# A change to a kernel

A Trainium2 kernel in raw Bass. Each change is traced through the code before it is run; then its result is given, and at the end why.

## The inputs

From the reference program:

~~~python
kernel_name = 'mk_adj_preln_d1_adj_256_1eaeac'
_drawn_inputs = setup_inputs
def setup_inputs(seed: int = 0):
    np.random.seed(seed)
    _w = jnp.asarray
    def _rec_inputs():
        import jax
        import jax.numpy as jnp
        _gk = jax.random.key(seed)
        x = -0.0005207 + 1.001 * jax.random.normal(jax.random.fold_in(_gk, 1), (8, 2048, 256), jnp.float32)
        _w = (1.0 + jnp.arange(2048, dtype=jnp.float32)) ** -0.5
        _w = _w / _w.mean()
        _pij = jnp.clip(0.00390625 * _w[:, None] * _w[None, :], 0.0, 1.0)
        _a = jax.random.uniform(jax.random.fold_in(_gk, 2), (8, 2048, 2048)) < _pij
        adj = _a.astype(jnp.int32)
        return x, adj
    x, adj = _rec_inputs()
    def _L0_gnn_setup():
        import jax, jax.numpy as jnp
        import numpy as np
        B, N, D = (8, 1024, 256)
        H, HO = (4, 64)
        T = 5
        NEG = -1000000000.0
        EPS = 1e-06
        key = jax.random.key(seed)
        ks = jax.random.split(key, 6)
        nodes_embed = jax.random.normal(ks[0], (B, N, D), dtype=jnp.float32)
        node_adj = jax.random.randint(ks[1], (B, N, N), 0, T + 1)
        W = jax.random.normal(ks[2], (H, D, HO), dtype=jnp.float32) * (1.0 / np.sqrt(D))
        a_src = jax.random.normal(ks[3], (H, T, HO), dtype=jnp.float32) * 0.1
        a_dst = jax.random.normal(ks[4], (H, T, HO), dtype=jnp.float32) * 0.1
        bias = jnp.zeros((H, HO), dtype=jnp.float32)
        ln_gamma = jnp.ones((H, HO), dtype=jnp.float32)
        ln_beta = jnp.zeros((H, HO), dtype=jnp.float32)
        return {'nodes_embed': nodes_embed, 'node_adj': node_adj, 'W': W, 'a_src': a_src, 'a_dst': a_dst, 'bias': bias, 'ln_gamma': ln_gamma, 'ln_beta': ln_beta}
    _L0_gnn_all = _L0_gnn_setup()
    _L0_gnn_in = {k: v for k, v in _L0_gnn_all.items() if k in ('W', 'a_src', 'a_dst', 'bias', 'ln_gamma', 'ln_beta', )}
    del _L0_gnn_all
    return {
        "x": x,
        "adj": adj,
        "L0_gnn_W": _L0_gnn_in["W"],
        "L0_gnn_a_src": _L0_gnn_in["a_src"],
        "L0_gnn_a_dst": _L0_gnn_in["a_dst"],
        "L0_gnn_bias": _L0_gnn_in["bias"],
        "L0_gnn_ln_gamma": _L0_gnn_in["ln_gamma"],
        "L0_gnn_ln_beta": _L0_gnn_in["ln_beta"],
    }
def setup_inputs(seed=0):
    import zlib
    import numpy as np
    out = dict(_drawn_inputs(seed))
    spreads = {'L0_gnn_bias': (0.0, 0.1), 'L0_gnn_ln_gamma': (1.0, 0.2), 'L0_gnn_ln_beta': (0.0, 0.1)}
    factors = {}
    for name, (base, spread) in spreads.items():
        noise = np.random.default_rng([zlib.crc32(name.encode()), seed]).standard_normal(out[name].shape)
        drawn = base * np.exp(spread * noise) if base else spread * noise
        out[name] = jnp.asarray(drawn.astype(out[name].dtype))
    for name, factor in factors.items():
        out[name] = (out[name] * factor).astype(out[name].dtype)
    return out
~~~

## The kernel

This version passes the check below. Parts that the changes do not touch are left out, as marked.

~~~python
from contextlib import ExitStack
import concourse.bass as bass
from concourse import mybir
P = 128
HEADS, HEAD_DIM, TYPES = 4, 64, 5
DIM = HEADS * HEAD_DIM
KC = DIM // P
AUG = HEAD_DIM + 1
PROJ = 2 * HEADS * TYPES
SRC, DST = 0, HEADS * TYPES
GCOLS = HEADS * 4 * AUG
UNIT_TILES = 4
UNIT = UNIT_TILES * P
# ... lines 14 to 17 left out
START = 24
def done(n):
    return n + START + 1
def freed(n, depth):
    return n + START + 1 - depth
def wait_apart(engine, semaphore, value, passed):
    engine.wait_ge(semaphore, value)
    engine.sem_inc(passed, 1)
# ... lines 26 to 31 stand in the diff
AX = mybir.AxisListType
def build(nc, x, adj, W, a_src, a_dst, bias, gamma, beta, out):
    batches, nodes, _ = x.shape
    tiles = nodes // P
    all_tiles = batches * tiles
    units = all_tiles // UNIT_TILES
    batch_units = tiles // UNIT_TILES
# ... lines 39 to 42 left out
    h_dram = nc.dram_tensor("h_rows", (batches * nodes, HEADS * AUG), F32).ap()
    uv_dram = nc.dram_tensor("uv_rows", (batches * nodes, GCOLS), F16).ap()
    score_dram = nc.dram_tensor("score_rows", (batches * nodes, PROJ), F32).ap()
    scoreT_dram = nc.dram_tensor("score_cols", (PROJ, batches * nodes), F32).ap()
    hsum_dram = nc.dram_tensor("h_sum", (batches, 2 * HEADS * AUG), F16).ap()
    keep = ExitStack()
    with keep:
        def sb(stack, name, shape, dt):
            return stack.enter_context(nc.sbuf_tensor(name, shape, dt))
        def ps(stack, name, shape, dt):
            return stack.enter_context(nc.psum_tensor(name, shape, dt))
# ... lines 54 to 59 stand in the diff
        beta_b = sb(keep, "beta_b", [P, DIM], F32)
        rho = sb(keep, "rho", [P, all_tiles, HEADS], F32)
        neg_d = sb(keep, "neg_d", [P, batches * HEADS * tiles], F32)
        eps = sb(keep, "eps", [P, 2], F32)
        extremes = sb(keep, "extremes", [P, 3, HEADS], F32)
        degree = sb(keep, "degree", [P, all_tiles + 8], F32)
        sum_aa = sb(keep, "sum_aa", [P, 2 * UNIT_TILES], F32)
        verdict = sb(keep, "verdict", [P, 1], I32)
        edge = [sb(keep, f"edge{i}", [P, tiles * P], I32) for i in (0, 1)]
        a_row = [sb(keep, f"a_row{i}", [P, tiles, P], BF16) for i in (0, 1)]
        edge_loaded = [sem(keep, f"edge_loaded{i}") for i in (0, 1)]
        cast_done, a_turned = sem(keep, "cast_done"), sem(keep, "a_turned")
        uv0 = sb(keep, "uv0", [P, tiles, HEADS, 4 * AUG], F16)
        casts = (edge, a_row, edge_loaded, cast_done, a_turned)
        with ExitStack() as early:
            wx = sb(early, "wx", [P, KC, DIM + PROJ], F32)
# ... lines 76 to 94 stand in the diff
        a_t = sb(s, "a_t", [P, HEADS // 2, PROJ], F32)
        w_t = sb(s, "w_t", [P, HEADS // 2, KC, P], F32)
        w_ps = ps(s, "w_ps", [P, HEADS // 2, KC, P], F32)
        v_ps = ps(s, "v_ps", [P, KC, 256], F32)
# ... lines 99 to 102 left out
        with nc.Block() as block:
            @block.sync
            def _(sp):
                for h in range(HEADS):
                    sp.dma_start(wx[:, :, h * HEAD_DIM:(h + 1) * HEAD_DIM],
                                 W[h].rearrange("(k p) e -> p k e", p=P)).then_inc(loaded, 16)
# ... lines 109 to 112 left out
                for first, a in ((SRC, a_src), (DST, a_dst)):
                    for h in range(HEADS):
                        row, col = (h % 2) * HEAD_DIM, first + h * TYPES
                        with nc.allow_non_contiguous_dma(reason="1280 numbers, once"):
                            sp.dma_start(a_t[row:row + HEAD_DIM, h // 2, col:col + TYPES],
                                         a[h].rearrange("t e -> e t")).then_inc(a_loaded, 16)
                for row, to in ((bias, bias_b), (gamma, gamma_b), (beta, beta_b)):
                    flat = row.rearrange("h e -> (h e)").rearrange("(o n) -> o n", o=1)
                    sp.dma_start(to[:, :], flat.to_broadcast([P, DIM])).then_inc(broadcast, 16)
                sp.wait_ge(broadcast, 48)
            @block.gpsimd
            def _(pool):
                nc.gpsimd.memset(a_t[:], 0.0).then_inc(a_clear, 1)
                nc.gpsimd.memset(eps[:, 0:1], LN_EPS)
# ... lines 127 to 132 stand in the diff
                for ident in (ident16, ident32):
                    nc.gpsimd.affine_select(out=ident[:], in_=ident[:], compare_op=ALU.not_equal,
                                            fill=1.0, base=0, pattern=[[-1, P]],
                                            channel_multiplier=1).then_inc(made, 1)
            @block.tensor
            def _(pe):
                pe.wait_ge(loaded, 16 * HEADS)
                pe.wait_ge(made, 3)
                for pair in range(HEADS // 2):
# ... lines 142 to 162 left out
def rows_block(nc, sb, ps, sem, batches, tiles, groups, x_rows, adj_rows, wx, ident32, rho, neg_d,
# ... lines 164 to 170 left out
    edge, a_row, edge_loaded, cast_done, a_turned = casts
    WHOLES = 8
    with ExitStack() as s:
# ... lines 174 to 185 left out
        hsum = sb(s, "hsum", [1, 2, HEADS * AUG], F16)
# ... lines 187 to 195 left out
        stats_done, mv_done, dev_done = sem(s, "stats_done"), sem(s, "mv_done"), sem(s, "dev_done")
# ... lines 197 to 207 left out
        sum_stored, passed = sem(s, "sum_stored"), sem(s, "passed")
# ... lines 209 to 211 left out
        def at(b):
# ... lines 213 to 230 left out
        with nc.Block() as block:
# ... lines 232 to 309 left out
            def _(act):
                def take_deviation(b):
                    act.wait_ge(mv_done, done(b))
                    act.wait_ge(rstd_done, freed(b, 1))
                    nc.scalar.activation(deviation[:], mean_var[:, :, 1], ACT.Sqrt,
                                         bias=eps[:, 0:1]).then_inc(dev_done, 1)
# ... lines 316 to 422 left out
            def _(dve):
# ... lines 424 to 466 left out
                def make_uv(b, q, t):
# ... lines 468 to 471 left out
                    dve.wait_ge(lo_done, freed(tiles * b + t, WHOLES))
# ... lines 473 to 488 left out
                def take_sum(b):
                    dve.wait_ge(sum_made, done(b))
                    dve.wait_ge(sum_stored, 16 * (b + START))
                    nc.vector.tensor_copy(heads_of(hsum[:, 0, :])[:, :, 0:HEAD_DIM],
                                          heads_of(sum_ps[0:1, 0:DIM])).then_inc(max_done, 1)
                def take_sum_lo(b):
                    dve.wait_ge(max_done, done(3 * b + 1))
                    nc.vector.tensor_tensor(heads_of(hsum[:, 1, :])[:, :, 0:HEAD_DIM],
                                            heads_of(sum_ps[0:1, 0:DIM]),
                                            heads_of(hsum[:, 0, :])[:, :, 0:HEAD_DIM],
                                            ALU.subtract).then_inc(sum_copied, 1)
                def take_batch_max(b, q):
                    dve.wait_ge(e_copied, done(tiles * b + tiles - 1))
                    dve.wait_ge(max_done, done(3 * b - 1))
                    wait_apart(dve, pair_max_done, done(pairs * b + pairs - 1), passed)
# ... lines 504 to 562 left out
def load_edge_tile(sp, adj_rows, edge, edge_loaded, m, slot):
    sp.dma_start(edge[slot][:], adj_rows[bass.ds(m * P, P), :]).then_inc(edge_loaded[slot], 16)
def cast_edge_tile(nc, act, edge, a_row, edge_loaded, degree, cast_done, m, slot):
    act.wait_ge(edge_loaded[slot], 16 * done(m // 2))
# ... lines 567 to 620 stand in the diff
                                             sem(s, "gamma_done"))
        y_based, y_done = sem(s, "y_based"), sem(s, "y_done")
        def over(t, n=HEAD_DIM):
            return t.unsqueeze(2).to_broadcast([P, UNIT_TILES, n])
        def row_of_head(row, h):
            cols = row[:, h * HEAD_DIM:(h + 1) * HEAD_DIM]
            return cols.unsqueeze(1).to_broadcast([P, UNIT_TILES, HEAD_DIM])
# ... lines 628 to 652 stand in the diff
                def add_to_y(g, i):
                    h, q = i % HEADS, i // HEADS % 2
                    pool.wait_ge(scale_done, done(g))
                    nc.gpsimd.tensor_tensor(scaled[:], scaled[:], row_of_head(gamma_b, h), ALU.mult
                                            ).then_inc(gamma_done, 1)
                    pool.wait_ge(gamma_done, done(g))
                    if h == 0:
                        pool.wait_ge(y_based, done(g // HEADS))
# ... lines 661 to 667 stand in the diff
                    if not first:
                        add_to_y(g - 1, i - 1)
                for i in range(body):
# ... lines 671 to 676 left out
            def _(sp):
                def load_scores(unit, h):
                    row = SRC + h * TYPES
                    cols = bass.ds(unit % units * UNIT, UNIT)
                    sp.dma_start(s_row[:, h, :], scoreT_dram[row:row + 1, cols].to_broadcast([P, UNIT])
                                 ).then_inc(s_loaded[h], 16)
# ... lines 683 to 691 stand in the diff
                    sp.dma_start(uv[q][:, part * UNIT_TILES:(part + 1) * UNIT_TILES, :, :].rearrange(
                        "p t h c -> p t (h c)"),
                        rows.rearrange("(t p) c -> p t c", p=P)).then_inc(uv_loaded, 16)
                def unit_rows(dram, k):
                    return dram[bass.ds(k * UNIT, UNIT), :].rearrange("(t p) d -> p t d", p=P)
                def store(k, q):
                    sp.wait_ge(y_done, done(HEADS * k + HEADS - 1))
                    sp.dma_start(unit_rows(out_rows, k), y[q][:]).then_inc(y_stored[q], 16)
                def unit(k, u, first):
                    q = u % 2
                    sp.wait_ge(m_made, done(2 * (k // batch_units * tiles) - 1))
                    wait_apart(sp, uv_loaded, 16 * (2 * (k + batch_units) + START), passed)
                    load_uv(k + batch_units, 1 - u // batch_units, u % batch_units)
                    load_sums(k + batch_units, 1 - u // batch_units, u % batch_units)
                    sp.wait_ge(h_used, freed(HEADS * k, HEADS + 1))
                    sp.dma_start(h_own[q][:], unit_rows(h_dram, k)).then_inc(own_loaded[q], 16)
                    sp.wait_ge(y_stored[q], 16 * (k // 2 + START))
# ... lines 709 to 715 stand in the diff
                                       (h + CAST_AHEAD + 1) % 2)
                        if h == 3 and not first:
# ... lines 718 to 723 stand in the diff
                for m in range(4, CAST_AHEAD + 1):
                    sp.wait_ge(cast_done, done(m - 2))
                    load_edge_tile(sp, adj_rows, edge, edge_loaded, m, m % 2)
                for u in range(2 * batch_units):
                    unit(u, u, u == 0)
                if batches > 2:
                    with sp.Fori(1, batches // 2) as i:
# ... lines 731 to 736 stand in the diff
            def _(act):
                def cast(m, slot):
                    act.wait_ge(a_turned, freed(2 * m + 1, 4))
# ... lines 740 to 764 stand in the diff
                        act.wait_ge(s_loaded[h], 16 * done(p // HEADS))
                        act.wait_ge(unit_ready, done(p // HEADS))
                    act.wait_ge(masks_done, freed(chunks * p + c, chunks))
                    for j in range(4):
                        col = h * tiles + 4 * c + j
                        last = nc.scalar.activation(step[slot][:, j, :], s_row[:, h, :], ACT.Sign,
                                                    scale=-1.0, bias=neg_now[parity][:, col:col + 1])
                    last.then_inc(step_done, 1)
                def take_products(p, h, pair):
                    act.wait_ge(m_made, done(2 * p + pair))
                    if pair == 0:
                        act.wait_ge(folded, freed(p, 2))
                    nc.scalar.activation(seg[h % 2][:, 2 * pair:2 * pair + 2, :],
                                         m_ps[pair][:, :, 0:4 * AUG], ACT.Copy).then_inc(m_copied, 1)
                def head_deviation(g):
                    act.wait_ge(var_done, done(g))
                    nc.scalar.activation(stat[:, 2, :], stat[:, 1, :], ACT.Sqrt, bias=eps[:, 1:2],
# ... lines 782 to 804 stand in the diff
                    if m < 2:
# ... lines 806 to 816 stand in the diff
                    turn(i, i, i < 2, False)
                if passes > 2 * body:
                    with act.Fori(1, passes // body - 1) as r:
# ... lines 820 to 826 left out
            def _(pe):
                def transpose(m, i, half):
                    if half == 0:
                        pe.wait_ge(cast_done, done(m))
                    pe.wait_ge(at_done, freed(2 * m + half, 2))
                    for j in range(half_tiles):
# ... lines 833 to 869 stand in the diff
                        last.then_inc(chunk_used, 1)
# ... lines 871 to 892 stand in the diff
                                transpose(p + T_AHEAD, i + T_AHEAD, c // 2)
            @block.vector
            def _(dve):
                def prepare_unit(k, parity):
                    now = neg_d[:, bass.ds(k % units // batch_units * (HEADS * tiles), HEADS * tiles)]
                    nc.vector.tensor_copy(neg_now[parity][:], now).then_inc(unit_ready, 1)
                STEPS = 6
                def own(g, steps):
# ... lines 901 to 908 stand in the diff
                    rows = rho[:, bass.ds(g // HEADS * UNIT_TILES, UNIT_TILES), i % HEADS]
                    nc.vector.tensor_tensor(num[:], both[:, :, 0:AUG], over(rows, AUG), ALU.mult
# ... lines 911 to 918 stand in the diff
                    own(g, 3)
                    dve.wait_ge(scale_done, done(g - 2))
                    nc.vector.tensor_tensor(o[i % 2][:], num[:, :, 0:HEAD_DIM], over(rden[:]), ALU.mult
                                            ).then_inc(fin_step, 1)
                def add_bias(g, i):
                    own(g, 4)
                    nc.vector.tensor_tensor(o[i % 2][:], o[i % 2][:], row_of_head(bias_b, i % HEADS),
                                            ALU.add).then_inc(fin_step, 1)
                def relu_add_h(g, i):
                    h, parity = i % HEADS, i // HEADS % 2
                    own(g, 5)
                    if h == 0:
                        dve.wait_ge(own_loaded[parity], 16 * (2 * (g // body) + 2 + START))
                    nc.vector.scalar_tensor_tensor(
                        out=o[i % 2][:], in0=o[i % 2][:], scalar=0.0,
                        in1=h_own[parity][:, :, h * AUG:h * AUG + HEAD_DIM],
                        op0=ALU.max, op1=ALU.add).then_inc(h_used, 1)
                def head_sum(g, i):
                    dve.wait_ge(h_used, done(g))
                    nc.vector.tensor_reduce(stat[:, 0, :], o[i % 2][:], axis=AX.X, op=ALU.add
                                            ).then_inc(fin_step, 1)
                def centre(g, i):
                    own(g, 6)
                    nc.vector.scalar_tensor_tensor(out=o[i % 2][:], in0=over(stat[:, 0, :]),
                                                   scalar=1.0 / HEAD_DIM, in1=o[i % 2][:],
                                                   op0=ALU.mult, op1=ALU.subtract).then_inc(centred, 1)
                def variance(g):
                    dve.wait_ge(squared, done(g))
                    nc.vector.tensor_reduce(stat[:, 1, :], sq[:], axis=AX.X, op=ALU.add
                                            ).then_inc(var_done, 1)
                def invert_deviation(g):
                    dve.wait_ge(dev_done, done(g))
                    nc.vector.reciprocal(stat[:, 3, :], stat[:, 2, :]).then_inc(rstd_done, 1)
                def scale(g, i):
                    dve.wait_ge(rstd_done, done(g))
                    dve.wait_ge(y_done, done(g - 1))
                    nc.vector.scalar_tensor_tensor(out=scaled[:], in0=o[i % 2][:], scalar=-1.0,
                                                   in1=over(stat[:, 3, :]), op0=ALU.mult,
                                                   op1=ALU.mult).then_inc(scale_done, 1)
                def mask_free(p, c):
                    if c < chunks - 1:
                        dve.wait_ge(chunk_used, freed((chunks - 1) * p + c, 2 * (chunks - 1)))
                    else:
                        dve.wait_ge(m_made, freed(2 * p + 1, 4))
                by_dve = [c for c in range(chunks) if c not in by_act]
                def above_tile(p, i, j):
                    h, parity = i % HEADS, i // HEADS % 2
                    if j == 0:
                        dve.wait_ge(s_loaded[h], 16 * done(p // HEADS))
                    one = nc.vector.tensor_scalar(
                        above[by_dve.index(j // 4)][:, j % 4, :], s_row[:, h, :],
                        neg_now[parity][:, h * tiles + j:h * tiles + j + 1], ALL_BITS,
                        ALU.is_gt, ALU.mult)
                    if j % 4 == 3:
                        one.then_inc(above_done, 1)
                def mask_chunk(p, i, c):
                    mask_free(p, c)
                    if c in by_act:
                        slot = by_act.index(c)
                        dve.wait_ge(step_done, done(len(by_act) * p + slot))
                        bits = step[slot]
                    else:
                        slot = by_dve.index(c)
                        dve.wait_ge(above_done, done(len(by_dve) * p + slot))
                        bits = above[slot]
                    cols = slice(4 * c, 4 * c + 4)
# ... lines 985 to 995 stand in the diff
                    if h == 2:
                        prepare_unit(k + 1, 1 - parity)
                    if h == 0:
                        dve.wait_ge(at_done, done(2 * (UNIT_TILES * k + UNIT_TILES - 1) + 1))
                        nc.vector.tensor_tensor(sum_aa[:], sum_aa[:], squares[parity][:], ALU.add)
# ... lines 1001 to 1028 stand in the diff
                    divide(g, ig)
                    above_tile(p, i, 10)
                    add_bias(g, ig)
                    above_tile(p, i, 11)
# ... lines 1033 to 1042 stand in the diff
                    fold_parts(g, i)
                    variance(g - 1)
                    times_rho(g, i)
                    add_v_part(g)
# ... lines 1047 to 1049 left out
                    head_sum(g, i)
                    invert_deviation(g - 1)
                    centre(g, i)
# ... lines 1053 to 1060 stand in the diff
                    turn(i, i, i > 2)
                with dve.Fori(1, passes // body) as r:
                    for i in range(body):
# ... lines 1064 to 1069 left out
def verdict_block(nc, sb, ps, sem, all_tiles, extremes, degree, sum_aa, verdict):
    with ExitStack() as s:
        sums = sb(s, "sums", [P, 2], F32)
# ... lines 1073 to 1077 left out
        with nc.Block() as block:
            @block.vector
            def _(dve):
                nc.vector.tensor_reduce(sums[:, 0:1], degree[:, 0:all_tiles], axis=AX.X, op=ALU.add)
                nc.vector.tensor_reduce(sums[:, 1:2], sum_aa[:], axis=AX.X, op=ALU.add).then_inc(summed, 1)
# ... lines 1083 to 1087 left out
                nc.vector.scalar_tensor_tensor(
                    out=good[:, 4, :], in0=total[:, 0:1].to_broadcast([P, HEADS]),
                    scalar=EDGE_ROOT * EDGE_ROOT, in1=total[:, 1:2].to_broadcast([P, HEADS]),
                    op0=ALU.mult, op1=ALU.is_equal).then_inc(step, 1)
# ... lines 1092 to 1103 left out
def general_block(nc, sb, ps, sem, batches, tiles, all_tiles, x_rows, adj_rows, out_rows, h_dram,
                  score_dram, scoreT_dram, ident32, bias_b, gamma_b, beta_b, eps, verdict):
    span = tiles * P
    with ExitStack() as s:
# ... lines 1108 to 1128 left out
        head_done, var_done, dev_done = sem(s, "g_head_done"), sem(s, "g_var_done"), sem(s, "g_dev_done")
        y_done, y_stored, chain = sem(s, "g_y_done"), sem(s, "g_y_stored"), sem(s, "g_chain")
# ... lines 1131 to 1135 left out
        with nc.Block() as block:
            @block.sync
            def _(sp):
                wrong = sp.value_load(verdict[0:1, 0:1], min_val=0, max_val=1)
                with sp.If(wrong > 0):
                    for one in (head_done, product_done):
                        sp.sem_inc(one, 1)
                    sp.sem_inc(y_stored, 16)
                    with sp.Fori(0, all_tiles) as n:
# ... lines 1145 to 1147 left out
                        for to, row in ((edge, adj_rows), (source, score_dram), (x_own, x_rows)):
                            sp.dma_start(to[:], row[rows, :]).then_inc(own_loaded, 16)
                        sp.dma_start(by_head(h_own), h_dram[rows, :].rearrange(
                            "p (h e) -> p h e", h=HEADS)[:, :, 0:HEAD_DIM]).then_inc(own_loaded, 16)
                        for h in range(HEADS):
                            sp.wait_ge(head_done, HEADS * n + h + 1)
                            first = DST + h * TYPES
# ... lines 1155 to 1166 left out
            def _(act):
                wrong = act.value_load(verdict[0:1, 0:1], min_val=0, max_val=1)
                with act.If(wrong > 0):
                    with act.Fori(0, all_tiles) as n:
                        for h in range(HEADS):
# ... lines 1172 to 1175 left out
                            for quarter in range(tiles // 4):
                                cols = slice(4 * quarter, 4 * quarter + 4)
# ... lines 1178 to 1280 left out
~~~

## The check

Each version is built for the chip and then run in the instruction-level simulator with its race detector on. The run must end, and the outputs must be finite and agree with the reference within bounds. A version can fail by a data race, a semaphore race, a deadlock, NaN or inf, wrong values, a read of memory that it has not written, or a refusal by the build. The simulator fills memory that was never written with NaN and refuses most reads of bytes that still belong to an earlier tile. The race detector takes semaphore waits and drains, with what follows from them, as order. Queue order serves between TensorE's matmuls and transposes, except in the row-tile case below; on another engine it does not order a compute instruction's write after an earlier compute instruction's read, whatever the distance. It also counts as data races, when nothing orders them, two engines on one PSUM bank and 32-partition quadrant, reads included; two matmuls from different row tiles of one tiling mode into one bank and quadrant; and two Pool instructions in which different Q7 cores both read or both write the same 16 partitions, the cores being counted from each operand's start partition. A wait on an engine's compute instruction covers its earlier compute instructions. Most reads of SBUF or PSUM bytes last written under another tensor's name are refused, padding included.

## Change 1, to the kernel above

~~~diff
--- before.py
+++ after.py
@@ -26,6 +26,7 @@
 F32, F16, BF16, I32 = mybir.dt.float32, mybir.dt.float16, mybir.dt.bfloat16, mybir.dt.int32
 F8, I8, U8 = mybir.dt.float8e4, mybir.dt.int8, mybir.dt.uint8
 EDGE_ROOT = 8.0
+NONE_AT_ALL = 2.0 ** -60
 ALL_BITS = 255.0
 ALU = mybir.AluOpType
 ACT = mybir.ActivationFunctionType
@@ -54,6 +55,7 @@
         def sem(stack, name):
             return stack.enter_context(nc.semaphore(name))
         ident16 = sb(keep, "ident16", [P, P], BF16)
+        eps_row = sb(keep, "eps_row", [1, P], BF16)
         ident32 = sb(keep, "ident32", [P, P], F32)
         bias_b = sb(keep, "bias_b", [P, DIM], F32)
         gamma_b = sb(keep, "gamma_b", [P, DIM], F32)
@@ -76,19 +78,19 @@
             xt = [sb(early, f"xt{q}", [P, tiles, DIM], F32) for q in (0, 1)]
             stats = sb(early, "stats", [P, tiles, 6], F32)
             x_loaded = [sem(early, f"x_loaded{q}") for q in (0, 1)]
-            setup_block(nc, sb, ps, sem, W, a_src, a_dst, bias, gamma, beta, wx, ident16, ident32,
+            setup_block(nc, sb, ps, sem, W, a_src, a_dst, bias, gamma, beta, wx, ident16, eps_row, ident32,
                         bias_b, gamma_b, beta_b, eps, extremes, sum_aa, x_rows, xt, x_loaded,
                         stats)
             rows_block(nc, sb, ps, sem, batches, tiles, groups, x_rows, adj_rows, wx, ident32, rho,
                        neg_d, eps, extremes, h_dram, uv_dram, score_dram, scoreT_dram, hsum_dram,
                        xt, stats, x_loaded, degree, casts, uv0)
         edges_block(nc, sb, ps, sem, batches, tiles, units, batch_units, x_rows, adj_rows, out_rows,
-                    h_dram, uv_dram, scoreT_dram, hsum_dram, ident16, bias_b, gamma_b, beta_b,
+                    h_dram, uv_dram, scoreT_dram, hsum_dram, ident16, eps_row, bias_b, gamma_b, beta_b,
                     rho, neg_d, eps, degree, sum_aa, casts, uv0)
         verdict_block(nc, sb, ps, sem, all_tiles, extremes, degree, sum_aa, verdict)
         general_block(nc, sb, ps, sem, batches, tiles, all_tiles, x_rows, adj_rows, out_rows, h_dram,
                       score_dram, scoreT_dram, ident32, bias_b, gamma_b, beta_b, eps, verdict)
-def setup_block(nc, sb, ps, sem, W, a_src, a_dst, bias, gamma, beta, wx, ident16, ident32,
+def setup_block(nc, sb, ps, sem, W, a_src, a_dst, bias, gamma, beta, wx, ident16, eps_row, ident32,
                 bias_b, gamma_b, beta_b, eps, extremes, sum_aa, x_rows, xt, x_loaded, stats):
     tiles = xt[0].shape[1]
     with ExitStack() as s:
@@ -127,6 +129,7 @@
                 nc.gpsimd.memset(eps[:, 1:2], HEAD_EPS)
                 nc.gpsimd.memset(extremes[:], 0.0)
                 nc.gpsimd.memset(sum_aa[:], 0.0)
+                nc.gpsimd.memset(eps_row[:], NONE_AT_ALL)
                 nc.gpsimd.memset(ident16[:], 0.0)
                 nc.gpsimd.memset(ident32[:], 0.0).then_inc(made, 1)
                 pool.wait_ge(made, 1)
@@ -567,54 +570,49 @@
     nc.scalar.activation(a_row[slot][:].rearrange("p t c -> p (t c)"), edge[slot][:], ACT.Copy,
                          accum_out=degree[:, bass.ds(m, 1)]).then_inc(cast_done, 1)
 def edges_block(nc, sb, ps, sem, batches, tiles, units, batch_units, x_rows, adj_rows, out_rows,
-                h_dram, uv_dram, scoreT_dram, hsum_dram, ident16, bias_b, gamma_b, beta_b,
+                h_dram, uv_dram, scoreT_dram, hsum_dram, ident16, eps_row, bias_b, gamma_b, beta_b,
                 rho, neg_d, eps, degree, sum_aa, casts, uv0):
     all_tiles = UNIT_TILES * units
     passes = all_tiles
     chunks = tiles // 4
-    by_act = (1, 3)
-    T_AHEAD, AV_AHEAD, CAST_AHEAD = 5, 3, 6
+    by_act = (0, 1, 3)
+    T_AHEAD, CAST_AHEAD = 5, 6
     half_tiles = tiles // 2
     body = 2 * UNIT_TILES
     edge, a_row, edge_loaded, cast_done, a_turned = casts
     with ExitStack() as s:
         at = [sb(s, f"at{i}", [P, tiles, UNIT], U8) for i in (0, 1)]
         mask = [sb(s, f"mask{i}", [P, tiles, UNIT], U8) for i in (0, 1)]
+        other = [sb(s, f"other{i}", [P, tiles, UNIT], U8) for i in (0, 1)]
         step = [sb(s, f"step{i}", [P, 4, UNIT], I8) for i in range(len(by_act))]
         above = [sb(s, f"above{i}", [P, 4, UNIT], U8) for i in range(chunks - len(by_act))]
         uv = [uv0, sb(s, "uv1", [P, tiles, HEADS, 4 * AUG], F16)]
-        hsum = sb(s, "hsum_b", [P, 2 * 2 * HEADS * AUG], F16)
+        hsum = sb(s, "hsum_b", [1, 2, HEADS, 2, 2, AUG], F16)
         s_row = sb(s, "s_row", [P, HEADS, UNIT], F32)
         h_own = [sb(s, f"h_own{i}", [P, UNIT_TILES, HEADS * AUG], F32) for i in (0, 1)]
         y = [sb(s, f"y{i}", [P, UNIT_TILES, DIM], F32) for i in (0, 1)]
         seg = [sb(s, f"seg{i}", [P, UNIT_TILES, 4 * AUG], F32) for i in (0, 1)]
-        av = [sb(s, f"av{i}", [P, UNIT_TILES, HEADS, AUG], F32) for i in (0, 1)]
         both = sb(s, "both", [P, UNIT_TILES, 2 * AUG], F32)
         num = sb(s, "num", [P, UNIT_TILES, AUG], F32)
-        v_part = sb(s, "v_part", [P, UNIT_TILES, AUG], F32)
         rden = sb(s, "rden", [P, UNIT_TILES], F32)
         o = [sb(s, f"o{i}", [P, UNIT_TILES, HEAD_DIM], F32) for i in (0, 1)]
         sq = sb(s, "sq", [P, UNIT_TILES, HEAD_DIM], F32)
         stat = sb(s, "stat", [P, 4, UNIT_TILES], F32)
         squares = [sb(s, f"squares{i}", [P, 2 * UNIT_TILES], F32) for i in (0, 1)]
         neg_now = [sb(s, f"neg_now{i}", [P, HEADS * tiles], F32) for i in (0, 1)]
-        neg_degree = [sb(s, f"neg_degree{i}", [P, 1], F32) for i in (0, 1)]
-        lone = [sb(s, f"lone{i}", [P, P], BF16) for i in (0, 1)]
         scaled = sb(s, "scaled", [P, UNIT_TILES, HEAD_DIM], F32)
         m_ps = [ps(s, f"m_ps{i}", [P, 2, 512], F32) for i in (0, 1)]
         a_ps = [ps(s, f"a_ps{i}", [P, half_tiles, P], BF16) for i in (0, 1)]
-        av_ps = [ps(s, f"av_ps{i}", [P, 512], F32) for i in (0, 1)]
         own_loaded = [sem(s, f"own_loaded{i}") for i in (0, 1)]
         s_loaded = [sem(s, f"s_loaded{h}") for h in range(HEADS)]
         y_stored = [sem(s, f"y_stored{i}") for i in (0, 1)]
         uv_loaded, passed, pe_passed = sem(s, "uv_loaded"), sem(s, "passed"), sem(s, "pe_passed")
-        at_done, unit_ready, degree_done = (sem(s, "at_done"), sem(s, "unit_ready"),
-                                            sem(s, "degree_done"))
-        lone_done, av_made, av_copied = sem(s, "lone_done"), sem(s, "av_made"), sem(s, "av_copied")
+        at_done, unit_ready = sem(s, "at_done"), sem(s, "unit_ready")
         step_done, masks_done = sem(s, "step_done"), sem(s, "masks_done")
+        others_done, sums_clear = sem(s, "others_done"), sem(s, "sums_clear")
         above_done = sem(s, "above_done")
         m_made, chunk_used, m_copied = sem(s, "m_made"), sem(s, "chunk_used"), sem(s, "m_copied")
-        fin_step, folded, av_used = sem(s, "fin_step"), sem(s, "folded"), sem(s, "av_used")
+        fin_step, folded = sem(s, "fin_step"), sem(s, "folded")
         h_used, centred, squared = sem(s, "h_used"), sem(s, "centred"), sem(s, "squared")
         var_done, dev_done = sem(s, "var_done"), sem(s, "dev_done")
         rstd_done, scale_done, gamma_done = (sem(s, "rstd_done"), sem(s, "scale_done"),
@@ -628,25 +626,18 @@
         with nc.Block() as block:
             @block.gpsimd
             def _(pool):
-                for one in (at_done, unit_ready, degree_done, lone_done, av_made,
-                            av_copied, step_done, above_done, masks_done, m_made, chunk_used, m_copied, folded,
-                            av_used, h_used, centred, squared, var_done, dev_done, y_based, y_done,
+                for one in (at_done, unit_ready, step_done, above_done, masks_done, others_done, m_made,
+                            chunk_used, m_copied, folded, h_used, centred, squared, var_done, dev_done, y_based, y_done,
                             rstd_done, scale_done, gamma_done):
                     pool.sem_inc(one, START)
                 for one in (*own_loaded, *s_loaded, *y_stored, uv_loaded):
                     pool.sem_inc(one, 16 * START)
+                nc.gpsimd.memset(hsum[:], 0.0).then_inc(sums_clear, 1)
                 def add_beta(k, q):
                     pool.wait_ge(own_loaded[q], 16 * (2 * (k // 2) + 2 + START))
                     nc.gpsimd.tensor_tensor(y[q][:], y[q][:],
                                             beta_b[:].unsqueeze(1).to_broadcast([P, UNIT_TILES, DIM]),
                                             ALU.add).then_inc(y_based, 1)
-                def take_v_part(g, i):
-                    h, q = i % HEADS, i // HEADS % 2
-                    if h == 0:
-                        pool.wait_ge(av_copied, done(g + UNIT_TILES - 1))
-                    pool.wait_ge(folded, done(g))
-                    nc.gpsimd.tensor_tensor(v_part[:], av[q][:, :, h, :], both[:, :, AUG:2 * AUG],
-                                            ALU.subtract).then_inc(av_used, 1)
                 def square(g, i):
                     pool.wait_ge(centred, done(g))
                     nc.gpsimd.tensor_tensor(sq[:], o[i % 2][:], o[i % 2][:], ALU.mult).then_inc(squared, 1)
@@ -661,7 +652,6 @@
                     cols = y[q][:, :, h * HEAD_DIM:(h + 1) * HEAD_DIM]
                     nc.gpsimd.tensor_tensor(cols, cols, scaled[:], ALU.add).then_inc(y_done, 1)
                 def turn(g, i, first):
-                    take_v_part(g, i)
                     if i % HEADS == 0:
                         add_beta(g // HEADS, i // HEADS % 2)
                     square(g, i)
@@ -683,9 +673,9 @@
                 def load_sums(g, q, part):
                     width = 2 * HEADS * AUG // batch_units
                     row = hsum_dram[bass.ds(g // batch_units % batches, 1), part * width:(part + 1) * width]
-                    first = (q * batch_units + part) * width
-                    sp.dma_start(hsum[:, first:first + width], row.to_broadcast([P, width])
-                                 ).then_inc(uv_loaded, 16)
+                    two = 2 * (part % 2)
+                    sp.dma_start(hsum[:, q, two:two + 2, 1, part // 2, :],
+                                 row.rearrange("o (h e) -> o h e", e=AUG)).then_inc(uv_loaded, 16)
                 def load_uv(g, q, part):
                     at = (g - batch_units) % (units - batch_units) + batch_units
                     rows = uv_dram[bass.ds(at * UNIT, UNIT), :]
@@ -709,7 +699,7 @@
                     sp.dma_start(y[q][:], unit_rows(x_rows, k)).then_inc(own_loaded[q], 16)
                     for h in range(HEADS):
                         p = HEADS * k + h
-                        wait_apart(sp, masks_done, done(chunks * p - 1), passed)
+                        wait_apart(sp, others_done, done(chunks * p - 1), passed)
                         load_scores(k + (h + 3) // HEADS, (h + 3) % HEADS)
                         sp.wait_ge(cast_done, done(p + CAST_AHEAD - 1))
                         load_edge_tile(sp, adj_rows, edge, edge_loaded, (p + CAST_AHEAD + 1) % all_tiles,
@@ -718,6 +708,7 @@
                             store(k - 1, 1 - q)
                 for h in range(3):
                     load_scores(0, h)
+                sp.wait_ge(sums_clear, 1)
                 for part in range(batch_units):
                     load_sums(0, 0, part)
                     sp.sem_inc(uv_loaded, 16)
@@ -731,6 +722,7 @@
                         for u in range(2 * batch_units):
                             unit(2 * batch_units * i + u, u, False)
                 store(units - 1, 1)
+                sp.wait_ge(uv_loaded, 16 * (2 * (units + batch_units) + START))
                 for q in (0, 1):
                     sp.wait_ge(y_stored[q], 16 * (START + units // 2))
             @block.scalar
@@ -740,25 +732,13 @@
                     cast_edge_tile(nc, act, edge, a_row, edge_loaded, degree, cast_done, m, slot)
                 def take_at(m, parity, it, half):
                     if it == 0 and half == 0:
-                        act.wait_ge(masks_done, freed(chunks * m, chunks * HEADS + 1))
+                        act.wait_ge(others_done, freed(chunks * m, chunks * HEADS + 1))
                     act.wait_ge(a_turned, done(2 * m + half))
                     nc.scalar.activation(
                         at[parity][:, half_tiles * half:half_tiles * (half + 1), it * P:(it + 1) * P],
                         a_ps[half][:], ACT.Square, scale=EDGE_ROOT,
                         accum_out=squares[parity][:, 2 * it + half:2 * it + half + 1]
                     ).then_inc(at_done, 1)
-                def mark_lone(n, slot):
-                    act.wait_ge(degree_done, done(n))
-                    act.wait_ge(av_made, freed(n, 2))
-                    nc.scalar.activation(lone[slot][:], ident16[:], ACT.Relu, bias=neg_degree[slot][:]
-                                         ).then_inc(lone_done, 1)
-                def take_av(n, parity, it):
-                    if it == 0:
-                        act.wait_ge(av_used, freed(n, HEADS + 1))
-                    act.wait_ge(av_made, done(n))
-                    nc.scalar.activation(av[parity][:, it, :, :].rearrange("p h e -> p (h e)"),
-                                         av_ps[it % 2][:, 0:HEADS * AUG], ACT.Copy
-                                         ).then_inc(av_copied, 1)
                 def compare(p, parity, h, c):
                     slot = by_act.index(c)
                     if slot == 0:
@@ -782,23 +762,21 @@
                                          scale=1.0 / HEAD_DIM).then_inc(dev_done, 1)
                 def turn(p, i, first, last):
                     h = i % HEADS
-                    m, n = i + T_AHEAD, i + AV_AHEAD
+                    m = i + T_AHEAD
                     ahead = (p + 1, (i + 1) // HEADS % 2, (i + 1) % HEADS)
                     if not last:
                         compare(*ahead, by_act[0])
                     cast(p + CAST_AHEAD, (i + CAST_AHEAD) % 2)
                     take_products(p, h, 0)
-                    take_av(p + AV_AHEAD, n // UNIT_TILES % 2, n % UNIT_TILES)
-                    mark_lone(p + AV_AHEAD + 1, (n + 1) % 2)
+                    if not last:
+                        compare(*ahead, by_act[1])
                     if not first:
                         head_deviation(p - 2)
+                    take_at(p + T_AHEAD, m // UNIT_TILES % 2, m % UNIT_TILES, 0)
                     if not last:
-                        compare(*ahead, by_act[1])
-                    take_at(p + T_AHEAD, m // UNIT_TILES % 2, m % UNIT_TILES, 0)
+                        compare(*ahead, by_act[2])
                     take_products(p, h, 1)
                     take_at(p + T_AHEAD, m // UNIT_TILES % 2, m % UNIT_TILES, 1)
-                for n in (0, 1):
-                    mark_lone(n, n)
                 for m in range(UNIT_TILES):
                     for half in (0, 1):
                         take_at(m, 0, m, half)
@@ -806,11 +784,8 @@
                         cast(m + 2, m % 2)
                 for c in by_act:
                     compare(0, 0, 0, c)
-                for n in range(AV_AHEAD):
-                    take_av(n, 0, n)
-                    if n + 2 <= AV_AHEAD:
-                        mark_lone(n + 2, n % 2)
-                        cast(n + 4, n % 2)
+                for m in (4, 5):
+                    cast(m, m % 2)
                 for half in (0, 1):
                     take_at(4, 1, 0, half)
                 for i in range(body):
@@ -833,37 +808,24 @@
                         last = nc.tensor.transpose(a_ps[half][:, j, :],
                                                    a_row[i % 2][:, half_tiles * half + j, :], ident16[:])
                     last.then_inc(a_turned, 1)
-                def multiply_a(n, i, q, c):
-                    parity, it = i // UNIT_TILES % 2, i % UNIT_TILES
-                    out = av_ps[it % 2][:, 0:HEADS * AUG]
-                    if c == 0:
-                        pe.wait_ge(av_copied, freed(n, 2))
-                        wait_apart(pe, at_done, done(2 * n + 1), pe_passed)
-                    for j in range(4 * c, 4 * c + 4):
-                        for part in (0, 1):
-                            v = slice((2 * part + 1) * AUG, (2 * part + 2) * AUG)
-                            nc.tensor.matmul(out, at[parity][:, j, it * P:(it + 1) * P].bitcast(F8),
-                                             uv[q][:, j, :, v], start=j == 0 and part == 0,
-                                             stop=False)
-                    if c == chunks - 1:
-                        pe.wait_ge(lone_done, done(n))
-                        for part in (0, 1):
-                            first = (2 * q + part) * HEADS * AUG
-                            last = nc.tensor.matmul(out, lone[it % 2][:], hsum[:, first:first + HEADS * AUG],
-                                                    start=False, stop=part == 1)
-                        last.then_inc(av_made, 1)
                 def multiply_m(p, i, pair, q, c):
                     h = i % HEADS
                     if c == 0:
                         wait_apart(pe, m_copied, freed(2 * p + pair, 2), pe_passed)
                     if pair == 0:
-                        wait_apart(pe, masks_done, done(chunks * p + c), pe_passed)
+                        wait_apart(pe, others_done, done(chunks * p + c), pe_passed)
                     for it in (2 * pair, 2 * pair + 1):
+                        sums = m_ps[pair][:, it % 2, 0:4 * AUG].rearrange("p (k l) -> p k l", k=2)
+                        if c == 0:
+                            nc.tensor.matmul(m_ps[pair][:, it % 2, 0:4 * AUG], eps_row[:],
+                                             hsum[:, q, h, :, :, :].rearrange("o k l e -> o (k l e)"),
+                                             start=True, stop=False)
                         for j in range(4 * c, 4 * c + 4):
-                            last = nc.tensor.matmul(m_ps[pair][:, it % 2, 0:4 * AUG],
-                                                    mask[i % 2][:, j, it * P:(it + 1) * P].bitcast(F8),
-                                                    uv[q][:, j, h, :], start=j == 0,
-                                                    stop=j == tiles - 1)
+                            tables = uv[q][:, j, h, :].rearrange("p (l k e) -> p k l e", l=2, k=2)
+                            for n, one in ((0, mask), (1, other)):
+                                last = nc.tensor.matmul(
+                                    sums[:, n, :], one[i % 2][:, j, it * P:(it + 1) * P].bitcast(F8),
+                                    tables[:, n, :, :], start=False, stop=j == tiles - 1 and n == 1)
                     if c == chunks - 1:
                         last.then_inc(m_made, 1)
                     elif pair == 1:
@@ -871,22 +833,16 @@
                 for m in range(UNIT_TILES):
                     for half in (0, 1):
                         transpose(m, m, half)
-                pe.wait_ge(uv_loaded, 16 * (2 * batch_units + START))
-                for n in range(AV_AHEAD):
-                    for c in range(chunks):
-                        multiply_a(n, n, 0, c)
                 for half in (0, 1):
                     transpose(UNIT_TILES, UNIT_TILES, half)
                 with pe.Fori(0, batches // 2) as r:
                     for i in range(2 * tiles):
                         p = 2 * tiles * r + i
                         q = i // tiles
-                        q_ahead = (i + AV_AHEAD) // tiles % 2
-                        if (i + AV_AHEAD) % tiles == 0:
-                            pe.wait_ge(uv_loaded, 16 * (2 * batch_units * (2 * r + q + 2) + START))
+                        if i % tiles == 0:
+                            pe.wait_ge(uv_loaded, 16 * (2 * batch_units * (2 * r + q + 1) + START))
                         for c in range(chunks):
                             multiply_m(p, i, 0, q, c)
-                            multiply_a(p + AV_AHEAD, i + AV_AHEAD, q_ahead, c)
                         for c in range(chunks):
                             multiply_m(p, i, 1, q, c)
                             if c % 2 == 0:
@@ -901,8 +857,9 @@
                     dve.wait_ge(fin_step, STEPS * g + steps)
                 def fold_parts(g, i):
                     dve.wait_ge(m_copied, done(2 * g + 1))
-                    nc.vector.tensor_tensor(both[:], seg[i % 2][:, :, 0:2 * AUG],
-                                            seg[i % 2][:, :, 2 * AUG:4 * AUG], ALU.add
+                    halves = seg[i % 2][:].rearrange("p t (k l e) -> p t k l e", k=2, l=2)
+                    nc.vector.tensor_tensor(both[:].rearrange("p t (k e) -> p t k e", k=2),
+                                            halves[:, :, :, 0, :], halves[:, :, :, 1, :], ALU.add
                                             ).then_inc(folded, 1)
                 def times_rho(g, i):
                     dve.wait_ge(folded, done(g))
@@ -911,8 +868,8 @@
                                             ).then_inc(fin_step, 1)
                 def add_v_part(g):
                     own(g, 1)
-                    dve.wait_ge(av_used, done(g))
-                    nc.vector.tensor_tensor(num[:], num[:], v_part[:], ALU.add).then_inc(fin_step, 1)
+                    nc.vector.tensor_tensor(num[:], num[:], both[:, :, AUG:2 * AUG], ALU.add
+                                            ).then_inc(fin_step, 1)
                 def divide(g, i):
                     own(g, 2)
                     nc.vector.reciprocal(rden[:], num[:, :, HEAD_DIM]).then_inc(fin_step, 1)
@@ -985,11 +942,13 @@
                     nc.vector.tensor_tensor(mask[i % 2][:, cols, :].bitcast(I32), bits[:].bitcast(I32),
                                             at[i // HEADS % 2][:, cols, :].bitcast(I32),
                                             ALU.bitwise_and).then_inc(masks_done, 1)
-                def negate_degree(n, slot):
-                    dve.wait_ge(cast_done, done(n))
-                    dve.wait_ge(lone_done, freed(n, 2))
-                    nc.vector.tensor_scalar(neg_degree[slot][:], degree[:, bass.ds(n, 1)], -1.0, None,
-                                            ALU.mult).then_inc(degree_done, 1)
+                def other_chunk(p, i, c):
+                    cols = slice(4 * c, 4 * c + 4)
+                    dve.wait_ge(masks_done, done(chunks * p + c))
+                    nc.vector.tensor_tensor(other[i % 2][:, cols, :].bitcast(I32),
+                                            at[i // HEADS % 2][:, cols, :].bitcast(I32),
+                                            mask[i % 2][:, cols, :].bitcast(I32),
+                                            ALU.bitwise_xor).then_inc(others_done, 1)
                 def begin(p, i):
                     h, parity = i % HEADS, i // HEADS % 2
                     k = p // HEADS
@@ -1001,28 +960,22 @@
                 def first_turn(p):
                     begin(p, p)
                     for c in range(chunks):
-                        if c in by_act:
-                            mask_chunk(p, p, c)
-                            n = 2 + len(by_act) * p + by_act.index(c)
-                            negate_degree(n, n % 2)
-                        else:
+                        if c in by_dve:
                             for j in range(4 * c, 4 * c + 4):
                                 above_tile(p, p, j)
-                            mask_chunk(p, p, c)
+                        mask_chunk(p, p, c)
+                        other_chunk(p, p, c)
                 def turn(p, i, older):
                     g, ig = p - 2, i - 2
                     begin(p, i)
-                    negate_degree(p + AV_AHEAD + 1, (i + AV_AHEAD + 1) % 2)
-                    above_tile(p, i, 0)
-                    above_tile(p, i, 1)
-                    above_tile(p, i, 2)
-                    above_tile(p, i, 3)
+                    mask_chunk(p, i, 0)
                     fold_parts(g, ig)
-                    mask_chunk(p, i, 0)
+                    other_chunk(p, i, 0)
+                    mask_chunk(p, i, 1)
                     if older:
                         variance(g - 1)
                     times_rho(g, ig)
-                    mask_chunk(p, i, 1)
+                    other_chunk(p, i, 1)
                     add_v_part(g)
                     above_tile(p, i, 8)
                     above_tile(p, i, 9)
@@ -1033,10 +986,12 @@
                     relu_add_h(g, ig)
                     mask_chunk(p, i, 2)
                     head_sum(g, ig)
+                    mask_chunk(p, i, 3)
+                    other_chunk(p, i, 2)
                     if older:
                         invert_deviation(g - 1)
-                    mask_chunk(p, i, 3)
                     centre(g, ig)
+                    other_chunk(p, i, 3)
                     if older:
                         scale(g - 1, ig - 1)
                 def last_turn(g, i):
@@ -1053,8 +1008,6 @@
                     scale(g - 1, i - 1)
                 prepare_unit(0, 0)
                 dve.wait_ge(unit_ready, done(0))
-                for n in (0, 1):
-                    negate_degree(n, n % 2)
                 for p in (0, 1):
                     first_turn(p)
                 for i in range(2, body):
~~~

### Trace

**Step 1. Hunks in order.**
- `NONE_AT_ALL = 2.0 ** -60`; `eps_row` [1,128] BF16 in `keep`, passed to setup and edges, memset by Pool.
- `by_act` becomes (0,1,3), so `by_dve` is [2]; `AV_AHEAD` goes.
- `other` x2 added; `step` 2→3, `above` 2→1; `hsum` becomes [1,2,4,2,2,65]; `av`, `v_part`, `neg_degree`, `lone`, `av_ps` and their semaphores go; `others_done` and `sums_clear` appear.
- Pool: memset of `hsum`; `take_v_part` gone.
- SP: `load_sums` layout, waits on `others_done`, a `sums_clear` wait, a final `uv_loaded` wait.
- ACT: `mark_lone`, `take_av` gone; compares reordered; `take_at` waits on `others_done`.
- PE: `multiply_a` gone; `multiply_m` opens with an `eps_row` product, then mask and other.
- DVE: `fold_parts` strides, `add_v_part` reads `both`, `other_chunk` added, turns reordered.

**Step 2. Space.** Added: `other` 16384, `hsum` 2080, `eps_row` 256. Removed: `av` 8320, `v_part` 1040, `lone` 512, plus small. Printed `keep` tensors come to 66,684 bytes and the edges tensors to 135,680, total 202,364 against the SBUF page's figure of about 208 KiB usable. About 10 KiB of that figure remains; unprinted lines could hold little more. PSUM falls: `m_ps` four banks, `a_ps` two.

**Step 3. Arithmetic of the split.** Is `uv` ordered (l k e)? The old fold added `0:2*AUG` to `2*AUG:4*AUG`, and the old v slice was `(2*part+1)*AUG`; so each head is u_hi, v_hi, u_lo, v_lo. `"p (l k e) -> p k l e"` gives u tables at n=0 and v at n=1, each [P,2,65]. Output `sums[:, n, :]` is 130 columns, ordered l then e. The fold reads `(k l e)` and adds l=0 to l=1, so `both` holds u then v. A 3-D moving operand with a 2-D output stood in `multiply_a` too, with equal counts. `other` is at xor mask; at is Square(8·1)=64, and mask is 64 or 0, so it is the complement, formerly av minus masked v. Values agree.

**Step 4. Rows without edges.** Old: `lone` gave weight 1. New: 2^-60 times `hsum` is added to every row's v half; the u half gets zeros from the memset. An isolated row divides 2^-60·sum by 2^-60·count, and the reciprocal near 2^49 is finite. Other rows are changed negligibly. 2^-60 is a BF16 power of two and BF16 by F16 was already used with `lone`.

**Step 5. `load_sums`.** Width is 520/4=130, two heads. Parts 0,1 are high sums of heads 0-1, 2-3; parts 2,3 low sums. Destination `[q, two:two+2, 1, part//2, :]` is [1,2,65], and the source matches. The memset's zeros come before the DMAs by `sp.wait_ge(sums_clear, 1)`; `sums_clear` has no START, so 1 is exact. PE sees the zeros through `uv_loaded`.

**Step 6. `uv_loaded` counts.** The prologue reaches 16·(8+24), and PE at i=0 waits on exactly that. Each unit adds 32 and first waits for all earlier loads, so no later DMA can fill the count. At pass 16 PE needs 16·(16+24), met after unit 3. Unit 4 overwrites slot 0 after `m_made` done(31), pass 15 pair 1, which covers the `hsum` reads too. At the end 32 units plus prologue give 72; SP's final wait names 2·36=72.

**Step 7. PSUM groups.** Each `it` has its own bank: [P,2,512] fp32. The `eps_row` matmul with start=True covers columns 0:260 at c=0, setting every bit; all later matmuls add. Columns 0:130 never see stop=True; the Trainium skill's PSUM page says last_mm has no observable effect, so that changes no value. Does K=1 against K=128 count as different row tiles? The listed race is row tiles of one tiling mode; K=1 starts at row 0, within the full tile's rows, and matmuls land in program order per the TensorE page.

**Step 8. Mask and other.** `mask_free` for c<3 waits on `chunk_used` index 3p+c−6, pass p−2 pair 1, whose last matmul is on `other`; c=3 uses `m_made` 2(p−2)+1. `other_chunk` follows the same chunk's `mask_chunk`, so its write is covered. Its read of mask waits `masks_done` 4p+c. PE waits `others_done` 4p+c, issued in order 0,1,2,3 in `turn`, which covers mask as well. Chunk 3's mask precedes other 2, but both counters stay in order. Overwriting `at` for m=4k waits on index 16k−17, the last chunk of unit k−2: exact.

**Step 9. Lost wait.** `above_tile` waits on `s_loaded` only at `j == 0`, and now j is 8..11. Is the DVE read of `s_row` unordered? ACT `compare` at slot 0 waits `s_loaded[h]`, and DVE's `mask_chunk(p, i, 0)` waits `step_done` done(3p) before `above_tile(p, i, 8)`, also in `first_turn`. That chain orders it. Rewriting the single `above` buffer: `other_chunk(p-1, .., 2)` waited on that mask's `masks_done` first. SP's overwrite waits `others_done` 4p−1, after all readers of pass p−1.

**Step 10. Cycles.** ACT turn p waits `var_done` p−2, produced in DVE turn p+1 after masks 0 and 1 of p+1. Those need step slots 0 and 1, and ACT issues both compares before `head_deviation`. Compare of chunk 3 follows, and DVE asks for it after variance. `take_at` with p+5=4k needs `others_done` 4p+3, in DVE turn p, already past. DVE turn p's `invert_deviation` p−3 comes from ACT turn p−1. PE's transpose at p needs cast p+5, from ACT turn p−1.

First trips: `compare(0,0,0,c)` needs scores issued before SP's edge loads; SP's m=6 waits cast 4, which follows the compares. Pass 1's compares need masks of pass 0, made in `first_turn(0)`. ACT turns 0 and 1 skip the deviation. Last: p=127 skips compares, and `take_at(132)` needs index 511, the final one.

**Step 11. `both` and `seg`.** `fold_parts(g+1)` overwrites `both` after `add_v_part(g)` read it; `divide` waits `own(g, 2)`, that reader's increment. `add_v_part` increments `fin_step` still, so six per g holds. ACT's `seg` rewrite waits `folded` p−2.

**Step 12. Operands.** XOR in I32 in SBUF is legal on VectorE. The fold has three free dims. `nc.gpsimd.memset(hsum[:], 0.0)` names five free dims, all contiguous; whether the builder merges them is not shown, the one open build doubt. `eps_row` is written in the setup block, under its own name, long before its reader.

**Step 13. Weighing.** No fault is found. The riskiest new access is DVE's `s_row` read without its own wait, closed by `dve.wait_ge(step_done, ...)` in chunk 0. Small doubts remain over the many-dim memset and the mixed-K accumulation. The forecast is that the version passes.

Verdict before the run: it passes the check (chance of passing: 80 in 100).

### Result

The version passed the check. It also gave the right result on a Trainium2 chip.

## Why change 1 passed

A near version failed with a semaphore race:

~~~text
SemaphoreRace: The program ends on core 0 but no engine of the core is ordered after these semaphore increments. Wait for each on core 0 before the program ends (a plain Pool drain also waits for Pool's own DMAs):
  semaphore $153 uv_loaded: SP (I-5949) (incremented it to 1536)
~~~

From that version to this one:

~~~diff
--- before.py
+++ after.py
@@ -723,4 +723,5 @@
                             unit(2 * batch_units * i + u, u, False)
                 store(units - 1, 1)
+                sp.wait_ge(uv_loaded, 16 * (2 * (units + batch_units) + START))
                 for q in (0, 1):
                     sp.wait_ge(y_stored[q], 16 * (START + units // 2))
~~~

The easiest place to break was the end of the program. Each `unit` issues `load_uv` and `load_sums` for `k + batch_units`, so the last four units load tables that no product uses. With 32 units and `batch_units` 4, the prologue puts 8 increments of 16 on `uv_loaded` and the units 64, 72 in all: 16·(72+24) = 1536, the value in the message.

Before the change PE looked three passes ahead. At `(i + AV_AHEAD) % tiles == 0` with r=3, q=1 it waited for `2 * batch_units * (2 * r + q + 2)` = 72, so the passing kernel was protected without a wait on SP. The change moves that wait to `i % tiles == 0` with `+ 1`; the last is 64, or 1408. SP's own last `wait_apart`, in unit 31, reaches 70, or 1504. Nothing then waits for 1536.

The near version lacks only `sp.wait_ge(uv_loaded, 16 * (2 * (units + batch_units) + START))` and is refused for exactly that increment, likely unit 31's `load_sums`, issued after its `load_uv`. The rule comes from the message: some engine must be ordered after each DMA's semaphore increment before the program ends. The added line waits for 1536, and this version passed in the simulator and on the chip. The near version on a chip: not run.

The trace in hindsight. The forecast was right. Step 6 decided it: it recounted 72 and found that SP's final wait names 72. It checked only the number; it did not see that PE's last wait had fallen from 72 to 64, which makes that line necessary, and step 13 named the `s_row` read as riskiest instead. The skip of compares at p=127 in step 10 rests on left-out loop lines, and the row count behind 2^49 in step 4 on left-out writes of the count column. The pass settles the doubts of steps 12 and 13 about the build of the many-dim memset and the mixed-K accumulation.

To carry over. When a change removes or moves a consumer's look-ahead wait, recount the last value that any engine waits for on each DMA semaphore against its final value, including loads whose data nobody uses.
